# A change to a kernel

A Trainium2 kernel in raw Bass. Each change is traced through the code before it is run; then its result is given, and at the end why.

## The inputs

From the reference program:

~~~python
kernel_name = 'mk_macaron_d1_jaxref_r8_ea3fe9'
_drawn_inputs = setup_inputs
def setup_inputs(seed: int=0):
    np.random.seed(seed)
    _w = jnp.asarray
    def _L0_attn_setup():
        import jax, jax.numpy as jnp
        import numpy as np
        import math
        WINDOW = 64
        N_HEAD = 16
        key = jax.random.key(seed)
        ks = jax.random.split(key, 5)
        B, L, D = (2, 512, 128)
        s = 0.02
        return {'x': jax.random.normal(ks[0], (B, L, D), dtype=jnp.float32), 'Wq': jax.random.normal(ks[1], (D, D), dtype=jnp.float32) * s, 'bq': jnp.zeros((D,), jnp.float32), 'Wk': jax.random.normal(ks[2], (D, D), dtype=jnp.float32) * s, 'bk': jnp.zeros((D,), jnp.float32), 'Wv': jax.random.normal(ks[3], (D, D), dtype=jnp.float32) * s, 'bv': jnp.zeros((D,), jnp.float32), 'Wo': jax.random.normal(ks[4], (D, D), dtype=jnp.float32) * s, 'bo': jnp.zeros((D,), jnp.float32)}
    _L0_attn_in = _L0_attn_setup()
    def _L0_ffn_setup():
        import jax, jax.numpy as jnp
        import numpy as np
        B, L, D = (2, 128, 128)
        HID, E, K = (256, 8, 2)
        key = jax.random.key(seed)
        ks = jax.random.split(key, 4)
        std = 0.02
        return {'x': jax.random.normal(ks[0], (B, L, D), dtype=jnp.float32), 'router_scale': jnp.ones((D,), dtype=jnp.float32), 'router_w': jax.random.normal(ks[1], (D, E), dtype=jnp.float32) * std, 'gating_w': jax.random.normal(ks[2], (E, 2, HID, D), dtype=jnp.float32) * std, 'linear_w': jax.random.normal(ks[3], (E, HID, D), dtype=jnp.float32) * std, 'per_expert_scale': jnp.ones((E,), dtype=jnp.float32)}
    _L0_ffn_in = _L0_ffn_setup()
    _d = {'L0_attn_x': _L0_attn_in['x'], 'L0_attn_Wq': _L0_attn_in['Wq'], 'L0_attn_bq': _L0_attn_in['bq'], 'L0_attn_Wk': _L0_attn_in['Wk'], 'L0_attn_bk': _L0_attn_in['bk'], 'L0_attn_Wv': _L0_attn_in['Wv'], 'L0_attn_bv': _L0_attn_in['bv'], 'L0_attn_Wo': _L0_attn_in['Wo'], 'L0_attn_bo': _L0_attn_in['bo'], 'L0_ffn_router_scale': _L0_ffn_in['router_scale'], 'L0_ffn_router_w': _L0_ffn_in['router_w'], 'L0_ffn_gating_w': _L0_ffn_in['gating_w'], 'L0_ffn_linear_w': _L0_ffn_in['linear_w'], 'L0_ffn_per_expert_scale': _L0_ffn_in['per_expert_scale']}
    _x0 = _d['L0_attn_x']
    _d['L0_attn_x'] = jax.random.normal(jax.random.fold_in(jax.random.key(seed), 1), (16, 256, 128), dtype=_x0.dtype)
    del _x0
    return _d
def setup_inputs(seed=0):
    import zlib
    import numpy as np
    out = dict(_drawn_inputs(seed))
    spreads = {'L0_attn_bq': (0.0, 0.8),
     'L0_attn_bk': (0.0, 0.8),
     'L0_attn_bv': (0.0, 0.381),
     'L0_attn_bo': (0.0, 0.1),
     'L0_ffn_router_scale': (1.0, 0.6),
     'L0_ffn_per_expert_scale': (1.0, 0.6)}
    factors = {'L0_attn_Wq': 8.0,
     'L0_attn_Wk': 8.0,
     'L0_attn_Wv': 8.0,
     'L0_ffn_router_w': 8.0,
     'L0_ffn_gating_w': 8.0,
     'L0_ffn_linear_w': 8.0}
    for name, (base, spread) in spreads.items():
        noise = np.random.default_rng([zlib.crc32(name.encode()), seed]).standard_normal(out[name].shape)
        drawn = base * np.exp(spread * noise) if base else spread * noise
        out[name] = jnp.asarray(drawn.astype(out[name].dtype))
    for name, factor in factors.items():
        out[name] = (out[name] * factor).astype(out[name].dtype)
    return out
~~~

## The kernel

This version passes the check below. Parts that the changes do not touch are left out, as marked.

~~~python
from contextlib import ExitStack
import concourse.bass as bass
from concourse import mybir
F32 = mybir.dt.float32
I32 = mybir.dt.int32
U32 = mybir.dt.uint32
ALU = mybir.AluOpType
ACT = mybir.ActivationFunctionType
AX_X = mybir.AxisListType.X
P = 128
NSEQ, L, D = 16, 256, 128
T = NSEQ * L // P
TG = 4
GROUPS = T // TG
H, DH, W = 16, 8, 64
C = L // W
TS = L // P
# ... lines 18 to 21 left out
KINDS = 4
QRING = 6
KRING = 3
LEAD, TAIL = 8, 5
QUICK = 5
AT_OUT, AT_NEW, AT_OLD, AT_PX, AT_SUM, MOVED = 2 * 128, 3 * 128, 3 * 128 + 8, 3 * 128 + 24, 3 * 128 + 56, 3 * 128 + 64
# ... lines 28 to 31 left out
REGION = NSEQ * L + P
RING = 4
XRING = 2 * RING
SLOTS = -(-((NSEQ * L * TOPK + E * (P - 1)) // P) // XRING) * XRING
SPARE = SLOTS - NSEQ * L * TOPK // P + 1
DENSE = 0
ORDER = (1, 0, 2, 3, 4, 5, 6, 7)
# ... lines 39 to 45 stand in the diff
PARTS = 4
DIRECT = 2
BOUNDED = "computed on chip from counts that add up to the tokens"
SCALE = float(DH) ** -0.5
# ... lines 50 to 53 left out
class Steps:
    def __init__(self, eng, sem):
        self.eng, self.sem, self.base, self.n = eng, sem, 0, 0
# ... lines 57 to 65 left out
    def enter(self, index, first, per):
        self.outside = self.base + self.n
        self.base, self.n, self.per = self.outside + (index - first) * per, 0, per
# ... lines 69 to 71 left out
def macaron(nc, x, wq, bq, wk, bk, wv, bv, wo, bo, rscale, rw, experts, pes, consts, picks, out):
    xs = nc.dram_tensor("xs_rows", [ROWS, D + 1], F32, kind="Internal").ap()
    ys = nc.dram_tensor("ys_rows", [TOPK * NSEQ * L + FILLERS * P, D], F32, kind="Internal").ap()
    x_tiles = x.rearrange("(t p) d -> p t d", p=P)
    out_tiles = out.rearrange("(t p) d -> p t d", p=P)
    ys_tiles = ys[0:TOPK * NSEQ * L, :].rearrange("(c t p) d -> p c t d", c=TOPK, p=P)
    with ExitStack() as ctx:
        def sb(name, shape, dt=F32):
            return ctx.enter_context(nc.sbuf_tensor(name, shape, dt))
        def sem(name):
            return ctx.enter_context(nc.semaphore(name))
        X = sb("X", [P, T, D])
        EXP = sb("EXP", [P, E * EW])
        WQ, WK, WV = [sb(name, [P, D]) for name in ("WQ", "WK", "WV")]
        WO = sb("WO", [P, D + 2 * E])
        BQ, BK = sb("BQ", [P, 1]), sb("BK", [P, 1])
        BQS, TINY = sb("BQS", [P, 1]), sb("TINY", [P, 1])
# ... lines 89 to 95 left out
        for n in (P, P, P, HQ, E, E, E * (TG * GROUPS + 1), SLOTS * E, E * E, SLOTS, T, FILLERS):
            parts.append(CN[:, o:o + n])
            o += n
        IDN, BEFORE, ONES, HMASK, IOTA, REG0, KTH, SIOTA, TRI, SROW, TOKEN, FROW = parts
        PICKS = sb("PICKS", [P, picks.shape[1]])
        SEL = PICKS[:, 0:(KINDS + 2) * P].rearrange("p (v k) -> p v k", k=P)
        QS = sb("QS", [P, 2, L])
        QM = sb("QM", [P, QRING, 2, HQ, W])
        K = sb("K", [P, KRING, L])
# ... lines 105 to 107 left out
        MOP = [sb(f"MOP{i}", [P, MOVED]) for i in range(2)]
# ... lines 109 to 113 left out
        ALL, LN, RT = [{m: sb(f"{m}_{which}", [P, n]) for m in ("mean", "var", "vareps", "rstd", "msq", "stok", "shift", "scale")}
                       for which, n in (("all", T), ("ln", TG), ("rt", TG))]
        BST, BSTR = sb("BST", [P, T // PARTS, 6]), sb("BSTR", [P, TG, 6])
# ... lines 117 to 143 left out
        XA = sb("XA", [P, TG, D])
        XAT = sb("XAT", [P, L])
        PS = ctx.enter_context(nc.psum_tensor("PS", [P, 8, 512], F32))
        HPS = [PS[:, i, :] for i in range(2)]
        XTP = [PS[:, 2 + i, 0:P] for i in range(2)]
        YPS = [PS[:, 6 + i, 0:D] for i in range(2)]
        ABANK = [PS[:, i, :] for i in range(2)]
        BBANK = [PS[:, 2 + i, :] for i in range(HG)]
        M0, M1 = PS[:, 6, :], PS[:, 7, :]
        PAIRED, TOKENS = M1[:, 0:2 * P], M1[:, 2 * P:4 * P]
        EARLY, SETUP = PS[:, 4, :], PS[:, 5, :]
        TURNED, XR = XNT[:, 0:2 * P + E], XNT[:, 2 * P + E:2 * P + 3 * E]
        BOR = WO[:, D + E:D + 2 * E]
        ROUTER = [PS[:, 4, :], PS[:, 5, :], PS[:, 6, :]]
# ... lines 158 to 160 left out
        DY = PS[:, 7, :]
# ... lines 162 to 184 left out
        lnvar_ready, lnrstd_ready = sem("lnvar_ready"), sem("lnrstd_ready")
# ... lines 186 to 188 left out
        xa_ready, vx_done, xat_ready, v_ready = sem("xa_ready"), sem("vx_done"), sem("xat_ready"), sem("v_ready")
        vm_ready, vm_zeroed = [sem(f"vm_ready{i}") for i in range(KRING)], sem("vm_zeroed")
        qk_done, q_ready, k_ready, qm_ready = sem("qk_done"), sem("q_ready"), sem("k_ready"), sem("qm_ready")
        s23_done, r2_done, r3_done = sem("s23_done"), sem("r2_done"), sem("r3_done")
        m23_ready, m01_ready, mt_done, mt_ready = sem("m23_ready"), sem("m01_ready"), sem("mt_done"), sem("mt_ready")
# ... lines 194 to 200 stand in the diff
        dense_first, dense_second, dense_gelu = sem("dense_first"), sem("dense_second"), sem("dense_gelu")
        dense_gated, dense_down, dense_added = sem("dense_gated"), sem("dense_down"), sem("dense_added")
        stored, groups_sent, tiles_sent = sem("stored"), sem("groups_sent"), sem("tiles_sent")
# ... lines 204 to 206 left out
        def group(i, ahead):
            g, r = divmod(i + ahead, TG)
            return g if r == 0 and 0 <= g < GROUPS else None
        def part_tiles(h):
            return slice(h * T // PARTS, (h + 1) * T // PARTS)
        def blk(t):
            return 0 <= t < T
        def seq(s):
            return 0 <= s < NSEQ
        def two_halves(bank, v):
            return bank[:, v * P:(v + 1) * P].rearrange("p (a q) -> p a q", q=W)
        def moved(i):
            return [n for n, t in enumerate((i, i - 3, i - 4)) if blk(t)]
        def old_rows(i):
            return i // TS + 1 if i >= 0 and i % TS == 0 and seq(i // TS + 1) else None
# ... lines 222 to 229 left out
        def moves(i):
            return moved(i) or counted(i) is not None
        block = ctx.enter_context(nc.Block())
        @block.sync
        def _(sp):
            for h in range(PARTS):
                sp.dma_start(X[:, part_tiles(h), :], x_tiles[:, part_tiles(h), :]).then_inc(x_loaded[h], 16)
            for dst, src in ((CN, consts), (RS, rscale), (RW, rw), (PES, pes), (WQ, wq), (WK, wk), (WV, wv),
                             (BQ, bq), (BK, bk), (BV, bv), (BO, bo)):
# ... lines 239 to 271 left out
            def middle_values(s):
                sp.wait_ge(v_ready, s + 1)
                sp.dma_start(VM[0:W, s % KRING, 2, :], VM[W:P, s % KRING, 0, :]).then_inc(vm_ready[s % KRING], 16)
                sp.dma_start(VM[W:P, s % KRING, 2, :], VM[0:W, s % KRING, 1, :]).then_inc(vm_ready[s % KRING], 16)
# ... lines 276 to 299 left out
        def _(pool):
# ... lines 301 to 309 left out
            def router_scales(st, at, done):
                rstd, msq, stok, n = st["rstd"][:, at], st["msq"][:, at], st["stok"][:, at], at.stop - at.start
                pool.tensor_tensor(rstd, st["vareps"][:, at], NHALF[:, 0:n], ALU.pow).then_inc(rstd_ready, 1)
# ... lines 313 to 317 left out
            def exponentials(ph):
                pool.wait_ge(diff_ready, GROUPS * (ph + 1))
                some = slice(0 if ph else TG, T)
# ... lines 321 to 336 left out
            def results(ph):
# ... lines 338 to 342 left out
                for s in range(WRITTEN[ph] * XRING):
                    result(s // XRING, s % XRING)
                    if ph == 0 and s == 3:
                        attention_scales(DENSE)
                with pool.Fori(WRITTEN[ph], PHASE_SLOTS[ph] // XRING) as i:
# ... lines 348 to 354 left out
            def attention_scales(g):
                pool.wait_ge(lnvar_ready, g + 1)
                need(pool, xa_ready, 2 * g)
                step(pool.tensor_tensor(LN["rstd"][:, :], LN["vareps"][:, :], NHALF[:, 0:TG], ALU.pow))
                pool.tensor_tensor(SD[:, tiles(g)], LN["vareps"][:, :], LN["rstd"][:, :], ALU.mult)
                pool.tensor_tensor(LN["shift"][:, :], LN["mean"][:, :], LN["rstd"][:, :], ALU.mult)\
                    .then_inc(lnshift_ready, 1)
            def output_bias(g):
                pool.wait_ge(xa_ready, 2 * (g + 1))
# ... lines 364 to 366 left out
            def scales_of(g):
                pool.wait_ge(var_ready, PARTS + g + 1)
                pool.tensor_tensor(NEW[1][:, :, :], NEW[0][:, :, :], NHALF[:, 0:2 * TG].rearrange("p (k t) -> p k t", k=2),
                                   ALU.pow).then_inc(scale_ready, 1)
                pool.wait_ge(scale_ready, g + 1)
# ... lines 372 to 380 stand in the diff
                if (g := group(i, -8)) is not None and g < QUICK:
                    scales_of(g)
                for lag, parts in ((12, (0, 1)), (13, (2, 3))):
                    if (g := group(i, -lag)) is not None and g < QUICK:
# ... lines 385 to 388 left out
                for lag, parts in ((10, (0, 1)), (11, (2, 3))):
                    if (g := group(i, -lag)) is not None and QUICK <= g < GROUPS - 1:
# ... lines 391 to 396 left out
                if (g := group(i, -7)) is not None and QUICK <= g < GROUPS - 1:
                    scales_of(g)
                if group(i, -8) == GROUPS - 1:
# ... lines 400 to 406 left out
            for i in range(T + TAIL):
# ... lines 408 to 411 left out
        def _(pe):
            offsets = [pe.alloc_register(f"weight_offset{r}") for r in range(RING)]
            def transposes_of_router(k, place, bank):
                pe.wait_ge(xn_ready, TG * (k + 1))
                need(pe, xnt_ready, k)
                for i in range(TG):
                    ins = pe.transpose(bank[:, i * P:(i + 1) * P], XN[:, 0, place, i, 0:D], IDN)
                ins.then_inc(rt_done, 1)
            def logits(k, bank, rows=XNT):
                need(pe, lg_used, k)
                pe.wait_ge(xnt_ready, k + 1)
                for i in range(TG):
                    ins = pe.matmul(bank[:, i * E:(i + 1) * E], rows[:, i * P:(i + 1) * P], RWS[:, :],
                                    start=True, stop=True)
                ins.then_inc(lg_done, 1)
            def prefixes(k, bank, at, last):
# ... lines 428 to 431 left out
                pe.matmul(bank[:, at:at + n], BEFORE, IND[:, :, :].rearrange("p t e -> p (t e)"), start=True, stop=False)
                ins = pe.matmul(bank[:, at:at + n], ONES, BT[:, 0:TG, :].rearrange("p t e -> p (t e)"), start=False, stop=True)
                if last:
                    ins = pe.matmul(bank[:, at + n:at + n + E], ONES, BT[:, TG, :], start=True, stop=True)
                return ins
            def ffn(ph):
                b, n = FIRST[ph], PHASE_SLOTS[ph]
                pe.wait_ge(table_ready, ph + 1)
                def transpose_in(s, r, rounds):
                    pe.wait_ge(xs_in[r], 16 * (rounds + 1 + b // XRING))
                    pe.transpose(XTP[r % 2], XS[:, r, 0:D], IDN).then_inc(xt_done, 1)
# ... lines 443 to 473 left out
                for s in range(WRITTEN[ph] * XRING):
# ... lines 475 to 477 left out
                    if ph == 0 and s == 1:
                        pe.transpose(SETUP[:, 0:P], WO[:, 0:D], IDN)
                        pe.transpose(SETUP[:, P:2 * P], BO[:, :], IDN)
                        pe.matmul(SETUP[:, 2 * P:2 * P + E], ONES, RWS[:, :], start=True, stop=True).then_inc(wr_done, 1)
                    if ph == 0 and s == 7:
                        pe.wait_ge(rwc_ready, 1)
                        for m in range(2):
                            ins = pe.matmul(SETUP[:, m * E:(m + 1) * E], TURNED[:, m * P:(m + 1) * P], RWC[:, :],
                                            start=True, stop=True)
                        ins.then_inc(wr_done, 1)
# ... lines 488 to 497 stand in the diff
                for r in range(XRING):
                    step(n // XRING - 1, r)
            def old_logits(bank, at):
                for a in range(TS):
                    pe.matmul(bank[:, at + a * E:at + (a + 1) * E], XAT[:, a * P:(a + 1) * P], RWC[:, :], start=True, stop=True)
            def strip(a):
                return slice(a * ROWS32, (a + 1) * ROWS32)
            def window(t, a, v):
                first = max(t % TS * 2 + v // 2 - 1, 0) * W
                return K[strip(a), t // TS % KRING, first:first + 2 * W]
            def own_twice(t, a):
# ... lines 509 to 518 stand in the diff
            def less_max(t, a, v):
                pick = KINDS + v if t % TS == 0 and v < 2 else v
                return pe.matmul(BBANK[a][:, v * P:(v + 1) * P], SEL[strip(a), pick, :], MOP[t % 2][strip(a), 0:P], start=False, stop=True,
                                 skip_group_check=True)
            def round_one(i):
                j = i - 1
                if blk(j):
                    need(pe, p01_ready, j)
                if blk(i + 1):
                    pe.wait_ge(k_ready, (i + 1) // TS + 1)
                    pe.wait_ge(qm_ready, i + 2)
                    need(pe, m01_ready, i + 1)
                for v in range(KINDS):
                    if blk(j):
                        score_t(j, 0, v)
                        score_t(j, 1, v)
                    if blk(i + 1):
                        score(i + 1, 2, v)
                        ins = score(i + 1, 3, v)
                if blk(i + 1):
                    ins.then_inc(s23_done, 1)
            def round_two(i):
                j = i - 1
                if not blk(j):
# ... lines 543 to 545 left out
                for v in range(KINDS):
# ... lines 547 to 551 left out
            def round_three(i):
                j = i - 1
                if not (blk(j) or blk(i + 1)):
                    return
                if blk(i + 1):
                    pe.wait_ge(m23_ready, i + 2)
                for v in range(KINDS):
                    if blk(j):
                        less_max(j, 2, v)
                        ins = less_max(j, 3, v)
                    if blk(i + 1):
                        score(i + 1, 0, v)
                        ins = score(i + 1, 1, v)
# ... lines 565 to 594 stand in the diff
                for n in moved(i):
                    if n == 0:
                        ins = pe.transpose(M0[:, 0:P], MB[i % 2][:, :], IDN)
                    if n == 1:
                        pe.wait_ge(os_ready, i - 2)
                        ins = pe.transpose(M0[:, P:2 * P], OS[:, :, :].rearrange("p h v -> p (h v)"), IDN)
                    if n == 2:
                        pe.wait_ge(mt_ready, i)
                        ins = pe.matmul(M0[:, AT_OUT:AT_OLD], MOP[(i - 1) % 2][:, P:2 * P], WO[:, 0:D + E], start=True, stop=True)
                if (g := counted(i)) is not None:
                    ins = prefixes(len(SENT) + g, M0, AT_PX, g == GROUPS - 1)
                ins.then_inc(mt_done, 1)
            def to_tokens(t):
                pe.wait_ge(pvs_ready, t + 1)
                need(pe, os_ready, t)
                for b in range(2):
                    ins = pe.transpose(TOKENS[:, b * P:(b + 1) * P], PVS[:, b, :], IDN)
                ins.then_inc(to_done, 1)
            def values(t):
                s, a = t // TS, t % TS
                pe.wait_ge(p23_ready, t + 1)
                if a == 0:
                    pe.wait_ge(v_ready, s + 1)
                else:
                    pe.wait_ge(vm_ready[s % KRING], 16 * 2 * (s // KRING + 1))
                for b in range(2):
                    for second in range(2):
                        for r in (None,) if a == 0 else (0, 1):
                            w = 0 if a == 0 else 2 if r == 0 else 1
                            for h in range(HQ):
                                x = b * 2 * HQ + 2 * h + second
                                p = PT[t % 2][:, x // HQ, :].rearrange("p (r h q) -> p r h q", r=2, q=W)[:, :, x % HQ, :]
                                out = two_halves(PAIRED, b)[strip(h)]
                                if r is not None:
                                    p, out = p[:, r, :], out[:, r, :]
                                o = x * ROWS32 - second * HALF
                                v = VM[:, s % KRING, w, o:o + ROWS32]
# ... lines 632 to 634 left out
            def attend(i):
                round_one(i)
                stage_bank_free(i)
                if blk(i):
                    need(pe, m01_ready, i + 1)
                if moves(i):
                    small_moves(i)
                if blk(i - 2):
                    values(i - 2)
                round_two(i)
# ... lines 645 to 653 stand in the diff
            pe.matmul(M1[:, 0:D], BVB[:, :], WO[:, 0:D], start=True, stop=True).then_inc(bvo_done, 1)
            rows_bank, logits_bank, prefixes_bank = ROUTER
            def dense_gates(e, second):
# ... lines 657 to 660 left out
                for c in (2, 3) if second else (0, 1):
                    ins = pe.matmul(PS[:, c, :], EXP[:, e * EW + c * P:e * EW + (c + 1) * P], XD, start=True, stop=True)
# ... lines 663 to 696 left out
            pe.wait_ge(v_ready, 1)
            pe.wait_ge(xat_ready, 2)
            pe.wait_ge(wr_ready, 2)
# ... lines 700 to 706 stand in the diff
        def _(act):
            def router_rows(k, bank, rows):
                act.wait_ge(rt_done, k + 1)
                need(act, lg_done, k)
                act.copy(rows, bank).then_inc(xnt_ready, 1)
            def second_rows(place):
                act.copy(XN[:, 1, place, :, 0:D], XN[:, 0, place, :, 0:D]).then_inc(xn2_ready, 1)
            def ffn(ph):
                b, n = FIRST[ph], PHASE_SLOTS[ph]
                def rows(s, r):
                    act.wait_ge(xt_done, b + s + 1)
                    need(act, h_done, b + s - 1)
                    act.copy(XST[r % 2][:, :], XTP[r % 2]).then_inc(xst_ready, 1)
# ... lines 720 to 729 left out
                written = WRITTEN[ph] * XRING
                for s in range(written):
                    step(s, s % RING)
                    if ph == 0 and s == 2:
                        act.wait_ge(wr_done, 1)
                        act.copy(TURNED, SETUP[:, 0:2 * P + E]).then_inc(wr_ready, 1)
                    if ph == 0 and s == 9:
                        act.wait_ge(wr_done, 2)
# ... lines 738 to 744 stand in the diff
                with act.Fori(written // RING, n // RING - 1) as i:
                    for r in range(RING):
                        step(i * RING + r, r)
                for s in range(n - RING, n):
                    step(s, s % RING)
            def spread_values(s, bank):
                to = VM[:, s % KRING, 0:TS, :].rearrange("p a (x c) -> p (a x) c", c=ROWS32)[:, :, 0:DH]
                return act.copy(to, bank[:, 0:L].rearrange("p (x v) -> p x v", v=DH))
            def probabilities(t, half):
                return act.activation(PT[t % 2][:, 2 * half:2 * half + 2, :], PS[:, 2 + 2 * half:4 + 2 * half, :], ACT.Exp)
            def mask_queries(s):
                act.wait_ge(q_ready, s + 1)
                need(act, r2_done, TS * (s + 1) - QRING)
                first = TS * s % QRING
                for h in range(HQ):
                    ins = act.activation(QM[:, first:first + TS, :, h, :],
                                         QS[:, s % 2, :].rearrange("p (t r q) -> p t r q", t=TS, q=W),
                                         ACT.Identity, scale=HMASK[:, h:h + 1])
                ins.then_inc(qm_ready, TS)
            def stage(i, bank=M0):
                s, odd = (i + 1) // TS + 1, (i + 1) % TS
                if odd:
                    if seq(s) or seq(s + 1):
# ... lines 768 to 781 stand in the diff
                act.wait_ge(lnshift_ready, g + 1)
                for a in range(half * TG // 2, (half + 1) * TG // 2):
                    ins = normalised(XA[:, a, :], g * TG + a, LN, a)
                ins.then_inc(xa_ready, 1)
# ... lines 786 to 790 left out
            def attend(i):
                if moves(i):
                    act.wait_ge(mt_done, i + 1)
                    need(act, res_done, i - 5)
                    if i % TS == 0 and i > 0 and seq(i // TS):
                        act.wait_ge(xr_used, i // TS + 1)
                    lo = moved(i)[0] * P if moved(i) else AT_PX
                    hi = (moved(i)[-1] + 1) * P + (E if 2 in moved(i) else 0) if moved(i) else MOVED
                    if old_rows(i) is not None:
                        hi = AT_PX
# ... lines 801 to 809 stand in the diff
                    attention_rows(g, 1)
                if (g := group(i, -9)) is not None and g < QUICK:
                    router_inputs(g, 0)
                if (g := group(i, -10)) is not None and g < QUICK:
                    router_inputs(g, 1)
                if (g := group(i, -11)) is not None and g < QUICK:
                    act.wait_ge(xn_ready, TG * (GROUPS + g + 1))
                    second_rows(g)
                if (g := group(i, -8)) is not None and g >= QUICK:
# ... lines 819 to 822 left out
                if blk(i - 2):
                    act.wait_ge(pv_done, i - 1)
                    act.copy(PVS[:, :, :].rearrange("p b q -> p (b q)"), PAIRED).then_inc(pvs_ready, 1)
                if blk(i - 1):
                    act.wait_ge(r2_done, i)
                    probabilities(i - 1, 0).then_inc(p01_ready, 1)
# ... lines 829 to 834 stand in the diff
            act.wait_ge(act_step, 1)
            def first_rows(k):
                g = ORDER[k]
# ... lines 838 to 840 left out
            def dense_gate(e):
                act.wait_ge(dense_first, e + 1)
                need(act, dense_gated, e - 1)
                act.activation(DG[e % 2], PS[:, 0:2, :], ACT.Gelu_apprx_tanh).then_inc(dense_gelu, 1)
# ... lines 845 to 855 left out
            dense_gate(E - 1)
            ffn(0)
            act.wait_ge(act_step, 2)
# ... lines 859 to 865 stand in the diff
            act.wait_ge(cw_ready, 1)
            for g in range(DIRECT, GROUPS):
                act.wait_ge(results_in[g], 16 * TOPK)
# ... lines 869 to 871 left out
        def _(dve):
# ... lines 873 to 877 left out
            def moments(st, at, sign=1.0, bst=BST):
                n = at.stop - at.start
                m0, q0, m1, q1 = (bst[:, 0:n, i] for i in (1, 2, 4, 5))
                step.wait()
                step.later(dve.tensor_tensor(MSUM[:, 0:n], m0, m1, ALU.add))
                step.later(dve.tensor_tensor(MDIF[:, 0:n], m0, m1, ALU.subtract))
                step(dve.tensor_tensor(M2S[:, 0:n], q0, q1, ALU.add))
                step.later(dve.tensor_scalar(st["mean"][:, at], MSUM[:, 0:n], 0.5 * sign, None, ALU.mult))
                step(dve.scalar_tensor_tensor(out=MDIF[:, 0:n], in0=MDIF[:, 0:n], scalar=0.25, in1=MDIF[:, 0:n],
                                              op0=ALU.mult, op1=ALU.mult))
                step(dve.scalar_tensor_tensor(out=st["var"][:, at], in0=M2S[:, 0:n], scalar=1.0 / D, in1=MDIF[:, 0:n],
                                              op0=ALU.mult, op1=ALU.add))
                return dve.tensor_scalar(st["vareps"][:, at], st["var"][:, at], LN_EPS, None, ALU.add)
            def row_ids(g, place):
                for c in range(TOPK):
                    step.later(dve.tensor_scalar(XN[:, c, place, :, D].bitcast(U32), TOKEN[:, tiles(g)],
                                                 float(c * NSEQ * L), None, ALU.add))
# ... lines 895 to 901 left out
            def scale_sums(g):
                dve.wait_ge(scale_ready, g + 1)
                step.wait()
                step(dve.tensor_tensor(LGS[:, :, :], LGX[:, tiles(g), :],
                                       RT["scale"].unsqueeze(2).broadcast_to([P, TG, E]), ALU.mult))
            def old_sums(s, rows):
                dve.wait_ge(lnshift_ready, s * TS // TG + 1)
                for a in range(TS):
                    t = s * TS + a
# ... lines 911 to 915 left out
            def scale_logits(k, stok, bank):
                dve.wait_ge(lg_done, k + 1)
                dve.tensor_tensor(LGS[:, :, :], bank[:, 0:TG * E].rearrange("p (t e) -> p t e", e=E),
# ... lines 919 to 940 left out
            def rows_in_regions(k, g, place, before, last):
# ... lines 942 to 949 left out
                dve.tensor_reduce(IDX[:, place, :, :], OHP[:, :, :, :], AX_X, ALU.max).then_inc(idx_ready, 1)
                if not last:
                    step.later(dve.tensor_tensor(BT[:, 0, :], BT[:, TG - 1, :], IND[:, TG - 1, :], ALU.add))
            def weigh(ph):
                dve.wait_ge(exp_ready, ph + 1)
                step(dve.tensor_tensor(OHD[:, :, :], OH[:, :, :, :].rearrange("p c t e -> p (c t) e"),
                                       PES[:, :].unsqueeze(1).broadcast_to([P, TOPK * T, E]), ALU.mult))
                step(dve.tensor_reduce(PK[:, :], OHD[:, :, :], AX_X, ALU.add))
                step(dve.tensor_scalar(WZ[:, :], EX[:, :], 1.0, None, ALU.add))
                step(dve.reciprocal(WZ[:, :], WZ[:, :]))
                step(dve.scalar_tensor_tensor(out=CW[:, :, 0], in0=PK[:, 0:T], scalar=0.5, in1=WZ[:, :],
                                              op0=ALU.mult, op1=ALU.mult))
                step(dve.tensor_tensor(WZ[:, :], WZ[:, :], EX[:, :], ALU.mult))
                step(dve.scalar_tensor_tensor(out=CW[:, :, 1], in0=PK[:, T:2 * T], scalar=0.5, in1=WZ[:, :],
                                              op0=ALU.mult, op1=ALU.mult))
            def table(ph):
# ... lines 966 to 968 left out
                dve.tensor_copy(END[:, :], sums).then_inc(totals_read, 1)
                dve.wait_ge(totals_read, ph + 1)
# ... lines 971 to 975 left out
                step(dve.tensor_reduce(NT[:, :], cmp, AX_X, ALU.add))
# ... lines 977 to 979 left out
                step(dve.tensor_reduce(END[:, :], tri, AX_X, ALU.add))
# ... lines 981 to 983 left out
                step(dve.tensor_reduce(EID[:, :], slt, AX_X, ALU.add))
                step(dve.tensor_tensor(slt, slt, NT[:, :].unsqueeze(1).broadcast_to([P, SLOTS, E]), ALU.mult))
                step(dve.tensor_reduce(ST0[:, :], slt, AX_X, ALU.add))
# ... lines 987 to 997 left out
            def ffn(ph):
# ... lines 999 to 1013 left out
                def ffn_round(i):
                    for r in range(XRING):
                        s = i * XRING + r
                        fixed = isinstance(s, int)
                        if not (fixed and s + 1 >= n):
                            gate(s + 1, r + 1)
                        result(s, r, i)
                        if not (fixed and s + 3 >= n):
                            gate_columns(s + 3, r + 3)
# ... lines 1023 to 1028 stand in the diff
                            dve.wait_ge(wr_ready, 1)
                            dve.scalar_tensor_tensor(out=RWC[:, :], in0=TURNED[:, 2 * P:], scalar=-1.0 / D, in1=RWS[:, :],
                                                     op0=ALU.mult, op1=ALU.add).then_inc(rwc_ready, 1)
# ... lines 1032 to 1039 left out
                for i in range(WRITTEN[ph]):
                    ffn_round(i)
                with dve.Fori(WRITTEN[ph], n // XRING - 1) as i:
                    ffn_round(i)
                ffn_round(n // XRING - 1)
            def combine(g, c):
                dve.wait_ge(yg_in[c], 16 * g)
                step.wait()
                if c > 0:
                    dve.wait_ge(yg_used[0], g)
                for i in range(TG):
                    last = i == TG - 1
                    weighted_sum(g * TG + i, YG[:, c, i, :], c).then_inc(yg_used[c] if last else dve_step, 1)
                    step.n += not last
            def input_stats(g, half):
                if half == 0:
                    need(dve, lnshift_ready, g)
                else:
                    need(dve, yg_used[TOPK - 1], g)
                step.wait()
                for i in range(half * TG // 2, (half + 1) * TG // 2):
                    step.later(dve.bn_stats(BST[:, i, :], X[:, g * TG + i, :]))
# ... lines 1062 to 1064 left out
            def combine_last():
# ... lines 1066 to 1074 left out
                for g in range(GROUPS):
                    first_done = step.base + step.n
                    if g + 1 < GROUPS:
                        first_sums(g + 1)
# ... lines 1079 to 1087 stand in the diff
                step(dve.reciprocal(RD[:, :], o[:, :, DH]))
# ... lines 1089 to 1108 stand in the diff
                    largest_two(g)
# ... lines 1110 to 1120 stand in the diff
                    one_hot(g, last=g == GROUPS - 1)
                if i == 0:
                    dve.wait_ge(wr_ready, 2)
                    dve.wait_ge(xr_ready, 1)
                    old_sums(0, XR)
                if (s := old_rows(i)) is not None:
                    dve.wait_ge(mt_ready, i + 1)
                    old_sums(s, MOP[i % 2][:, AT_OLD:AT_PX])
                if (g := counted(i)) is not None:
# ... lines 1130 to 1132 left out
                    rows_in_regions(len(SENT) + g, g, g, MOP[i % 2][:, AT_PX:AT_SUM], g == GROUPS - 1)
                if blk(i - 4):
# ... lines 1135 to 1138 left out
                    step.later(dve.tensor_tensor(LGX[:, t, :], LGX[:, t, :], MOP[i % 2][:, AT_NEW:AT_OLD], ALU.add))
                    dve.tensor_tensor(X[:, t, :], X[:, t, :], MOP[i % 2][:, AT_OUT:AT_NEW], ALU.add).then_inc(res_done, 1)
# ... lines 1141 to 1144 left out
                if (g := group(i, -7)) is not None:
                    need(dve, shift_ready, g)
                    need(dve, xn_ready, TG * (GROUPS + g))
                    step(moments(RT, slice(0, TG), -1.0, BSTR))
# ... lines 1149 to 1153 left out
            for b in MB:
                step.later(dve.memset(b[:, :].rearrange("p (a c) -> p a c", c=ROWS32)[:, :, KINDS:KINDS + 1], 1.0))
            def part_stats(h):
                dve.wait_ge(x_loaded[h], 16)
                tiles_of_part = part_tiles(h)
                for i in range(T // PARTS):
                    step.later(dve.bn_stats(BST[:, i, :], X[:, tiles_of_part.start + i, :]))
                moments(ALL, tiles_of_part).then_inc(var_ready, 1)
            def first_rows(k):
                g = ORDER[k]
                dve.wait_ge(rstd_ready, g * PARTS // GROUPS + 1)
                for i in range(TG):
                    t = g * TG + i
                    normalise(XN[:, 0, g, i, 0:D], t, ALL, slice(t, t + 1)).then_inc(xn_ready, 1)
            def part_shifts(h):
                at = part_tiles(h)
                dve.wait_ge(rstd_ready, h + 1)
                dve.scalar_tensor_tensor(out=ALL["shift"][:, at], in0=ALL["mean"][:, at], scalar=-1.0, in1=ALL["rstd"][:, at],
# ... lines 1172 to 1193 left out
            def dense_weights():
                dve.wait_ge(dense_exp, 1)
                at, n = tiles(DENSE), TG
                e = EX[:, at]
                step(dve.tensor_scalar(WZ[:, 0:n], e, 1.0, None, ALU.add))
                step(dve.reciprocal(WZ[:, 0:n], WZ[:, 0:n]))
                step(dve.tensor_tensor(DW[:, :, :], OH[:, 0, at, :], WZ[:, 0:n].unsqueeze(2).broadcast_to([P, n, E]), ALU.mult))
                step(dve.tensor_tensor(WZ[:, 0:n], WZ[:, 0:n], e, ALU.mult))
                step(dve.tensor_tensor(DA[:, :, :], OH[:, 1, at, :], WZ[:, 0:n].unsqueeze(2).broadcast_to([P, n, E]), ALU.mult))
# ... lines 1203 to 1205 left out
            def dense_gated_rows(e):
                dve.wait_ge(dense_second, e + 1)
                dve.wait_ge(dense_gelu, e + 1)
                dve.tensor_tensor(DV[e % 2], PS[:, 2:4, :], DG[e % 2], ALU.mult).then_inc(dense_gated, 1)
# ... lines 1210 to 1236 left out
                dense_rows(k)
            table(0)
            for k in range(GROUPS, E + 2):
# ... lines 1240 to 1248 stand in the diff
            ffn(1)
            weigh(1)
            dve.sem_inc(cw_ready, 1)
            combine_last()
def kernel(L0_attn_x, L0_attn_Wq, L0_attn_bq, L0_attn_Wk, L0_attn_bk, L0_attn_Wv, L0_attn_bv, L0_attn_Wo,
# ... lines 1254 to 1264 left out
    pick = np.zeros((P, KINDS + 2, P))
    for v in range(KINDS + 2):
        pick[part % ROWS32 == v % KINDS, v, :] = 1.0
    pick[part % ROWS32 == KINDS, KINDS:, W:] = MASKED
    picks = pick.reshape(P, -1).astype(np.float32)
    consts = np.concatenate([
# ... lines 1271 to 1274 left out
        np.tile(np.arange(SLOTS), (P, 1)), part[:, None] + np.arange(T) * P,
        part[:, None] + TOPK * NSEQ * L + np.arange(FILLERS) * P], axis=1).astype(np.float32)
    arrays = dict(
        x=np.asarray(L0_attn_x).reshape(NSEQ * L, D),
        wq=np.asarray(L0_attn_Wq).T, bq=np.asarray(L0_attn_bq).reshape(P, 1),
        wk=np.asarray(L0_attn_Wk).T, bk=np.asarray(L0_attn_bk).reshape(P, 1),
        wv=np.asarray(L0_attn_Wv).T, bv=np.asarray(L0_attn_bv).reshape(P, 1),
        wo=np.asarray(L0_attn_Wo).T, bo=rows(L0_attn_bo),
# ... lines 1283 to 1288 left out
    out = nc.dram_tensor("out", (NSEQ * L, D), F32, kind="ExternalOutput").ap()
    macaron(nc, out=out, **aps)
    r = run_bass_kernel_spmd(nc, [arrays], core_ids=[0])
    return np.asarray(r.results[0]["out"]).reshape(NSEQ, L, D)
~~~

## The check

Each version is built for the chip and then run in the instruction-level simulator with its race detector on. The run must end, and the outputs must be finite and agree with the reference within bounds. A version can fail by a data race, a semaphore race, a deadlock, NaN or inf, wrong values, a read of memory that it has not written, or a refusal by the build. The simulator fills memory that was never written with NaN and refuses most reads of bytes that still belong to an earlier tile. The race detector takes semaphore waits and drains, with what follows from them, as order. Queue order serves between TensorE's matmuls and transposes, except in the row-tile case below; on another engine it does not order a compute instruction's write after an earlier compute instruction's read, whatever the distance. It also counts as data races, when nothing orders them, two engines on one PSUM bank and 32-partition quadrant, reads included; two matmuls from different row tiles of one tiling mode into one bank and quadrant; and two Pool instructions in which different Q7 cores both read or both write the same 16 partitions, the cores being counted from each operand's start partition. A wait on an engine's compute instruction covers its earlier compute instructions. Most reads of SBUF or PSUM bytes last written under another tensor's name are refused, padding included.

## Change 1, to the kernel above

~~~diff
--- before.py
+++ after.py
@@ -39,7 +39,7 @@
 SENT = tuple(g for g in ORDER if g != DENSE)
 PHASE_SLOTS = (-(-((len(SENT) * TG * P * TOPK + E * (P - 1)) // P) // XRING) * XRING, SLOTS)
 FIRST = (0, PHASE_SLOTS[0])
-WRITTEN = (2, 1)
+WRITTEN = (3, 1)
 SENDS = (16 * TG * TOPK * len(SENT), 16 * TG * TOPK * (len(SENT) + GROUPS))
 ROWS = E * REGION + SPARE * P
 FILLERS = E + SPARE
@@ -194,7 +194,7 @@
         p01_ready, p23_ready, pv_done, pvs_ready = sem("p01_ready"), sem("p23_ready"), sem("pv_done"), sem("pvs_ready")
         to_done, os_ready, res_done = sem("to_done"), sem("os_ready"), sem("res_done")
         picks_loaded = sem("picks_loaded")
-        totals_read = sem("totals_read")
+        totals_read, third_done = sem("totals_read"), sem("third_done")
         wr_done, wr_ready, rwc_ready, xr_ready, xr_used = [sem(n) for n in ("wr_done", "wr_ready", "rwc_ready", "xr_ready", "xr_used")]
         scale_ready = sem("scale_ready")
         shifts_ready, dense_exp = sem("shifts_ready"), sem("dense_exp")
@@ -372,9 +372,10 @@
                 pool.tensor_tensor(RT["shift"][:, :], RT["mean"][:, :], RT["rstd"], ALU.mult).then_inc(shift_ready, 1)
             def attend(i):
                 if i == 0:
-                    attention_scales(1)
                     output_bias(0)
-                if (g := group(i, 7)) is not None:
+                if i in (1, 2):
+                    attention_scales(i)
+                if i > 2 and (g := group(i, 7)) is not None:
                     attention_scales(g)
                 if i > 0 and (g := group(i, 1)) is not None:
                     output_bias(g)
@@ -488,10 +489,19 @@
                     if ph == 0 and s == 12:
                         pe.wait_ge(xat_ready, 1)
                         old_logits(SETUP, 2 * E)
-                    if ph == 0 and s in (10, 12, 14):
+                    if ph == 0 and s in (10, 12, 14, 16):
                         i = s // 2 - 9
                         stage_bank_free(i)
                         stage(i, EARLY)
+                    if ph == 0 and s == 18:
+                        pe.wait_ge(k_ready, 2)
+                        pe.wait_ge(qm_ready, 1)
+                        pe.wait_ge(wr_ready, 2)
+                        pe.wait_ge(xr_ready, 1)
+                        first_scores(2).then_inc(s23_done, 1)
+                    if ph == 0 and s == 20:
+                        pe.wait_ge(m23_ready, 1)
+                        first_scores(0).then_inc(r3_done, 1)
                 with pe.Fori(WRITTEN[ph], n // XRING - 1) as i:
                     for r in range(XRING):
                         step(i, r)
@@ -509,10 +519,15 @@
                 return K[strip(a), t // TS % KRING, 0:W].unsqueeze(1).broadcast_to([ROWS32, 2, W])
             def queries(t, a, v):
                 return QM[strip(a), t % QRING, v // 2, v % 2 * 2:v % 2 * 2 + 2, :].rearrange("p h q -> p (h q)")
-            def score(t, a, v):
+            def score(t, a, v, banks=ABANK):
                 if t % TS == 0 and v // 2 == 0:
-                    return pe.matmul(two_halves(ABANK[a % 2], v), queries(t, a, v), own_twice(t, a), start=True, stop=True)
-                return pe.matmul(ABANK[a % 2][:, v * P:(v + 1) * P], queries(t, a, v), window(t, a, v), start=True, stop=True)
+                    return pe.matmul(two_halves(banks[a % 2], v), queries(t, a, v), own_twice(t, a), start=True, stop=True)
+                return pe.matmul(banks[a % 2][:, v * P:(v + 1) * P], queries(t, a, v), window(t, a, v), start=True, stop=True)
+            def first_scores(a):
+                for v in range(KINDS):
+                    score(0, a, v, (EARLY, SETUP))
+                    ins = score(0, a + 1, v, (EARLY, SETUP))
+                return ins
             def score_t(t, a, v):
                 return pe.matmul(BBANK[a][:, v * P:(v + 1) * P], window(t, a, v), queries(t, a, v), start=(v == 0), stop=False,
                                  skip_group_check=True)
@@ -565,30 +580,45 @@
                 ins.then_inc(r3_done, 1)
             def stage_bank_free(i):
                 s, odd = i // TS + 1, i % TS
-                if odd:
+                if i == 1:
+                    pe.wait_ge(v_ready, 2)
+                elif i == 2:
+                    pe.wait_ge(xat_ready, 3)
+                elif odd:
                     if seq(s + 1):
                         pe.wait_ge(xat_ready, s + 2)
                     elif seq(s):
                         pe.wait_ge(v_ready, s + 1)
                 elif seq(s):
                     pe.wait_ge(k_ready, s + 1)
+            def third_rows():
+                pe.wait_ge(xa_ready, 3)
+                for a in range(TS):
+                    ins = pe.transpose(M0[:, L + a * P:L + (a + 1) * P], XA[:, a, :], IDN)
+                ins.then_inc(third_done, 1)
+            def queries_and_keys(s, bank=M0):
+                pe.wait_ge(xat_ready, s + 1)
+                pe.matmul(bank[:, 0:L], WQ[:, :], XAT[:, :], start=True, stop=True)
+                pe.matmul(bank[:, L:2 * L], WK[:, :], XAT[:, :], start=True, stop=True).then_inc(qk_done, 1)
             def stage(i, bank=M0):
                 s, odd = (i + 1) // TS + 1, (i + 1) % TS
                 if odd:
+                    if i == 2:
+                        pe.wait_ge(k_ready, 3)
                     if seq(s):
                         for a in range(TS):
                             ins = pe.matmul(bank[:, a * P:(a + 1) * P], XAT[:, a * P:(a + 1) * P], WV[:, :],
                                             start=True, stop=True)
-                    if seq(s + 1):
+                    if seq(s + 1) and i != 0:
                         pe.wait_ge(xa_ready, s + 2)
                         for a in range(TS):
                             ins = pe.transpose(bank[:, L + a * P:L + (a + 1) * P], XA[:, (s + 1) * TS % TG + a, :], IDN)
                     if seq(s) or seq(s + 1):
                         ins.then_inc(vx_done, 1)
+                elif i == 1:
+                    third_rows()
                 elif seq(s):
-                    pe.wait_ge(xat_ready, s + 1)
-                    pe.matmul(bank[:, 0:L], WQ[:, :], XAT[:, :], start=True, stop=True)
-                    pe.matmul(bank[:, L:2 * L], WK[:, :], XAT[:, :], start=True, stop=True).then_inc(qk_done, 1)
+                    queries_and_keys(s, bank)
             def small_moves(i):
                 if old_rows(i) is not None:
                     old_logits(M0, AT_OLD)
@@ -645,9 +675,14 @@
                 round_three(i)
                 if moves(i):
                     pe.wait_ge(mt_ready, i + 1)
-                stage(i)
+                if i == 2:
+                    queries_and_keys(2)
+                else:
+                    stage(i)
                 if blk(i - 2):
                     to_tokens(i - 2)
+                if i == 2:
+                    stage(i)
             pe.wait_ge(w_loaded, 16 * WEIGHT_LOADS)
             pe.wait_ge(consts_set, 1)
             pe.wait_ge(bv_spread, 1)
@@ -700,7 +735,7 @@
             pe.wait_ge(xr_ready, 1)
             pe.wait_ge(yo_ready, PHASE_SLOTS[0])
             pe.wait_ge(picks_loaded, 16)
-            for i in range(-1, T + TAIL):
+            for i in range(T + TAIL):
                 attend(i)
             ffn(1)
         @block.scalar
@@ -738,7 +773,7 @@
                         act.copy(WO[:, D:D + 2 * E], SETUP[:, 0:2 * E]).then_inc(wr_ready, 1)
                     if ph == 0 and s in (7, 8):
                         attention_rows(DENSE, s - 7)
-                    if ph == 0 and s in (11, 13, 15):
+                    if ph == 0 and s in (11, 13, 15, 17):
                         stage((s - 1) // 2 - 9, EARLY)
                     if ph == 0 and s == 13:
                         act.copy(XR, SETUP[:, 2 * E:4 * E]).then_inc(xr_ready, 1)
@@ -768,14 +803,19 @@
                         act.wait_ge(vx_done, s + 2)
                     if seq(s):
                         spread_values(s, bank).then_inc(v_ready, 1)
-                    if seq(s + 1):
+                    if seq(s + 1) and i != 0:
                         act.copy(XAT[:, :], bank[:, L:2 * L]).then_inc(xat_ready, 1)
+                elif i == 1:
+                    act.wait_ge(third_done, 1)
+                    act.copy(XAT[:, :], bank[:, L:2 * L]).then_inc(xat_ready, 1)
                 elif seq(s):
-                    act.wait_ge(qk_done, s + 1)
-                    act.activation(QS[:, s % 2, :], bank[:, 0:L], ACT.Identity, bias=BQS[:, :], scale=SCALE)\
-                        .then_inc(q_ready, 1)
-                    act.activation(K[:, s % KRING, :], bank[:, L:2 * L], ACT.Identity, bias=BK[:, :]).then_inc(k_ready, 1)
-                    mask_queries(s)
+                    queries_and_keys(s, bank)
+            def queries_and_keys(s, bank=M0):
+                act.wait_ge(qk_done, s + 1)
+                act.activation(QS[:, s % 2, :], bank[:, 0:L], ACT.Identity, bias=BQS[:, :], scale=SCALE)\
+                    .then_inc(q_ready, 1)
+                act.activation(K[:, s % KRING, :], bank[:, L:2 * L], ACT.Identity, bias=BK[:, :]).then_inc(k_ready, 1)
+                mask_queries(s)
             def normalised(dst, t, st, a):
                 return act.activation(dst, X[:, t, :], ACT.Identity, bias=st["shift"][:, a:a + 1], scale=st["rstd"][:, a:a + 1])
             def attention_rows(g, half):
@@ -801,9 +841,6 @@
                     if counted(i) is not None:
                         hi = MOVED if counted(i) == GROUPS - 1 else AT_SUM
                     act.copy(MOP[i % 2][:, lo:hi], M0[:, lo:hi]).then_inc(mt_ready, 1)
-                if i == 0:
-                    attention_rows(1, 0)
-                    attention_rows(1, 1)
                 if (g := group(i, 5)) is not None:
                     attention_rows(g, 0)
                 if i > 0 and (g := group(i, 4)) is not None:
@@ -829,6 +866,11 @@
                 if blk(i - 1):
                     act.wait_ge(r3_done, i + 2)
                     probabilities(i - 1, 1).then_inc(p23_ready, 1)
+                if i == 1:
+                    attention_rows(1, 0)
+                    attention_rows(1, 1)
+                if i == 2:
+                    queries_and_keys(2)
                 stage(i)
             act.wait_ge(w_loaded, 16 * WEIGHT_LOADS)
             act.mul(BQS[:, :], BQ[:, :], SCALE).then_inc(act_step, 1)
@@ -859,7 +901,6 @@
             act.activation(TINY[:, :], BQ[:, :], ACT.Exp).then_inc(act_step, 1)
             act.wait_ge(act_step, 3)
             act.wait_ge(vm_zeroed, 2)
-            stage(-1)
             for i in range(T + TAIL):
                 attend(i)
             ffn(1)
@@ -1023,6 +1064,12 @@
                         if ph == 0 and fixed and s < 2:
                             dve.wait_ge(dense_added, TG * E)
                             input_stats(DENSE, s)
+                        if ph == 0 and fixed and s == 19:
+                            dve.wait_ge(s23_done, 1)
+                            maxima(0, 2, 4).then_inc(m23_ready, 1)
+                        if ph == 0 and fixed and s == 21:
+                            dve.wait_ge(r3_done, 1)
+                            maxima(0, 0, 4).then_inc(m01_ready, 1)
                         if ph == 0 and fixed and s == 2:
                             moments(LN, slice(0, TG), -1.0).then_inc(lnvar_ready, 1)
                         if ph == 0 and fixed and s == 3:
@@ -1079,9 +1126,9 @@
                     dve.wait_ge(dve_step, first_done)
                     for i in range(TG):
                         weighted_sum(g * TG + i, XN[:, 1, g, i, 0:D], 1).then_inc(combined, 1)
-            def maxima(t, first):
+            def maxima(t, first, at=0):
                 out = MB[t % 2][:, first * ROWS32:(first + 2) * ROWS32].rearrange("p (a c) -> p a c", a=2)[:, :, 0:KINDS]
-                return dve.tensor_reduce(out, PS[:, 0:2, :].rearrange("p a (v k) -> p a v k", k=P), AX_X, ALU.max, negate=True)
+                return dve.tensor_reduce(out, PS[:, at:at + 2, :].rearrange("p a (v k) -> p a v k", k=P), AX_X, ALU.max, negate=True)
             def divide(t):
                 dve.wait_ge(to_done, t + 1)
                 o = TOKENS.rearrange("p (h c) -> p h c", c=HALF)
@@ -1089,20 +1136,16 @@
                 dve.tensor_tensor(OS[:, :, :], o[:, :, 0:DH], RD[:, :].unsqueeze(2).broadcast_to([P, H, DH]),
                                   ALU.mult).then_inc(os_ready, 1)
             def attend(i):
-                if blk(i):
+                if blk(i) and i > 0:
                     dve.wait_ge(r3_done, i + 1)
                     maxima(i, 0).then_inc(m01_ready, 1)
                 if blk(i - 3):
                     divide(i - 3)
-                if i == 0:
-                    combine(1, 0)
-                    combine(1, 1)
-                    input_stats(1, 0)
-                    input_stats(1, 1)
-                    moments(LN, slice(0, TG), -1.0).then_inc(lnvar_ready, 1)
+                if i == 2:
+                    combine(2, 0)
                 if i > 0 and (g := group(i, 8)) is not None:
                     combine(g, 0)
-                if (g := group(i, 7)) is not None:
+                if i > 2 and (g := group(i, 7)) is not None:
                     input_stats(g, 0)
                 if (g := chosen(i)) is not None:
                     scale_sums(g)
@@ -1110,11 +1153,18 @@
                 if blk(i + 1):
                     dve.wait_ge(s23_done, i + 2)
                     maxima(i + 1, 2).then_inc(m23_ready, 1)
-                if (g := group(i, 8)) is not None:
-                    if i == 0:
-                        combine(g, 0)
+                if i == 0:
+                    weigh(0)
+                if i in (1, 2):
+                    if i == 1:
+                        combine(1, 0)
+                    combine(i, 1)
+                    input_stats(i, 0)
+                    input_stats(i, 1)
+                    moments(LN, slice(0, TG), -1.0).then_inc(lnvar_ready, 1)
+                if i > 0 and (g := group(i, 8)) is not None:
                     combine(g, 1)
-                if (g := group(i, 7)) is not None:
+                if i > 2 and (g := group(i, 7)) is not None:
                     input_stats(g, 1)
                     moments(LN, slice(0, TG), -1.0).then_inc(lnvar_ready, 1)
                 if (g := chosen(i)) is not None:
@@ -1240,9 +1290,6 @@
                 dense_sums(k)
                 dense_rows(k)
             ffn(0)
-            dve.wait_ge(s23_done, 1)
-            maxima(0, 2).then_inc(m23_ready, 1)
-            weigh(0)
             for i in range(T + TAIL):
                 attend(i)
             table(1)
~~~

### Trace

1. Hunks in order.
 - `WRITTEN = (3, 1)`: phase 0 unrolls 24 slots instead of 16, on PE, ACT, DVE and Pool.
 - New semaphore `third_done`.
 - Pool `attend`: `attention_scales(1)` at i=1 and `(2)` at i=2, instead of 1 at i=0 and `group(i, 7)` at i=1.
 - PE `ffn`: stage at s=16 (i=-1); `first_scores(2)` at s=18 and `first_scores(0)` at s=20, into banks 4 and 5.
 - PE `score` gains `banks`; `stage_bank_free`, `third_rows`, `queries_and_keys` and `stage` change for i=0,1,2.
 - PE loop starts at 0.
 - ACT: stage at s=17, `third_done` wait, `queries_and_keys(2)` at i=2, `attention_rows(1)` moved to i=1.
 - DVE: maxima of tile 0 inside `ffn` at s=19 and s=21; `weigh(0)` at attend i=0; combine and statistics of groups 1 and 2 at i=1, 2.

2. Early stages. PE s=10,12,14,16 gives i=-4,-3,-2,-1; ACT s=11,13,15,17 gives the same. At i=-4, (i+1)//2+1 = -1+1 → (-3)//2=-2, so s=-1, odd=1: seq(0) holds, transposing rows of sequence 0. i=-3: s=0, odd=0: q/k of sequence 0, qk_done 1. i=-2: s=0, odd: values of 0, transpose of sequence 1 (xa rows 2,3), vx_done 2. i=-1: s=1, even: q/k of sequence 1, qk_done 2. `xat_ready` is 2 after i=-2. The wait `xat_ready >= s+1 = 2` fits.

3. Bank freedom at s=16: `stage_bank_free(-1)` has s=-1//2+1=0, odd=1: seq(1), so `xat_ready >= 2`. EARLY (bank 4) was last read by ACT's XAT copy of i=-2, at s=15. Closed.

4. Does the ACT q/k at s=17 stall? `mask_queries(1)` needs `r2_done >= 2*2-6 = -2`: no wait. `k_ready` is 2, `qm_ready` is 4, `q_ready` is 2 after it. PE at s=18 waits `k_ready >= 2` (bank 4 read by K is finished, so bank 4 is free), `qm_ready >= 1`, `wr_ready >= 2`, `xr_ready >= 1` (SETUP's bank 5 read for XR done). All earlier ACT work is at s≤17. ACT `step(18)` cannot block ACT's s=17, as that precedes it. No cycle.

5. Row tiles: `score(0, 2, ...)` goes to banks[0], `score(0, 3)` to banks[1]. Strips 2 and 3 are different row tiles in different banks. Then `first_scores(0)` uses strips 0 and 1 in the same banks after `m23_ready >= 1`, which follows DVE's read. Before strip 2 in bank 4 came the q/k matmuls of full rows, drained via k_ready. Closed. Later writers of banks 4 and 5: `score_t(0, 2/3)` into BBANK 2, 3, that is `PS[:, 4]` and `PS[:, 5]`, at round two/three. Those need DVE's m01 maxima of banks 4 and 5 finished.

6. DVE order: s=19 waits `s23_done >= 1`; PE issues it at its s=18. PE at its later slots waits on DVE's gating of earlier slots; DVE's gate of s+1=20 precedes result(19) and needs PE's slot 20 gate matmuls. Does PE's s=20 hook `m23_ready >= 1` come after or before PE issues slot 21? The hook follows the step in s=20. DVE's block at r of s=19 sits after gate(20), result(19), gate_columns(22). Existing pattern: PE s=1 issues SETUP, ACT s=2; PE s=7 waits `rwc_ready`, which DVE makes at s=3. Here PE at s=20 has issued the gates of slot 20, and DVE runs gate_columns at s+3. The slack for m23 is one slot: DVE s=19 finishing vs PE s=20. gate_columns(s+3) takes weight columns, presumably without a read of PSUM. The printed lines do not decide this; DVE s=19's gate(20) is one ahead, which PE step(20) or earlier must issue. result(19) needs PE down projection of 19, at step 20 or before if PE is pipelined one behind. PE's step(20) precedes the hook, so gates of 20 and result of 19 are plausible.

7. Start of attend. Counts: `s23_done` 1, `m23_ready` 1, `r3_done` 1, `m01_ready` 1 at the loop. Formerly PE's i=-1 did round_one(-1): s23_done 1; round_three(-1): waits `m23_ready >= 1`, r3_done 1; stage(-1). All replaced. moves(-1) concerned `moved(-1)`: blk(-1), blk(-4) and blk(-5) all false, so no mt_done. Same counts.

8. PE i=0: round_one(0): j=-1, score(1, 2/3) into ABANK banks 0, 1 after `m01_ready >= 1`. Banks 0 and 1 held ffn HPS; `yo_ready >= PHASE_SLOTS[0]` covers those readers as before. `stage_bank_free(0)`: s=1, k_ready≥2, satisfied early: it frees M0 (bank 6). Bank 6 previously held YPS[0], read before yo_ready. small_moves(0) writes M0 transposes of MB[0]: needs `m01_ready >= 1`, which with the one-wait rule covers m23 too, both DVE.
 MB: DVE ones memset in `step.later`, earlier on the queue.

9. `old_logits(M0, AT_OLD)` at i=0: old_rows(0)=1, uses XAT of sequence 1; XAT holds sequence 1 (xat_ready 2) until the next overwrite, formerly stage(0), now stage(1). `first_scores` waits `wr_ready >= 2`. XAT readable: PE waits `xat_ready >= 2` in its prologue. ACT copies at i=0 with `hi = AT_PX`. 

10. PE stage(0): s=1, odd: i=0 so V of sequence 1 only, to bank 6, after `mt_ready >= 1`. vx_done: counts -4→1, -2→2, 0→3. ACT stage(0): waits `vx_done >= s+2 = 3`, spread_values(1), v_ready 2. No transposes, xat_ready stays 2. PE stage(1): s=2, even, `third_rows`: `stage_bank_free(1)` waits `v_ready >= 2`, frees M0 for small moves. third_rows waits `xa_ready >= 3`, transposing `XA[:, 0..1]`, rows of sequence 2 (group 1 half 0: xa_ready counts group 0 as 1, 2; group 1 as 3, 4). ACT `attention_rows(1, 0)` at i=1 precedes ACT stage(1). Good: M0 columns 256..511 against small moves at i=1: ACT read those after mt_done and PE waited `mt_ready >= 2`. XAT rewriting on ACT after `third_done`; earlier XAT readers on PE (V of 1, old_logits of 1) come before third_done. Closed. xat_ready 3.

11. ACT at i=1: before `attention_rows(1)` come waits mt_done 2, `r2_done >= 1`, `r3_done >= 3`: PE round_three(1) yields r3_done 3 (initial 1, i=0 → 2, i=1 → 3). round_three(1) waits `m23_ready >= 3`; DVE maxima(2, 2) at i=1 gives 3, before combine(1). PE round_two(1) for t=0 is fine. So ACT reaches attention_rows(1), which waits `lnshift_ready >= 2`. Pool `attention_scales(1)` at i=1 waits `lnvar_ready >= 2` and `xa_ready >= 2`. DVE at i=1 after maxima: combine(1,0), combine(1,1), stats, moments, lnvar_ready 2. combine waits `yg_in[c] >= 16`, sent by SP. `input_stats(1, 0)` needs `lnshift_ready >= 1`; half 1 needs `yg_used[1] >= 1`. combine(1,1) precedes it.

12. combine's count scheme: `yg_in[c] >= 16*g`, `yg_used` increments per g. SP loads YG for group g+1 after yg_used; ahead count unchanged in order: 1c0, 1c1, then 2c0 at DVE i=2 early, 2c1 later at i=2. `group(i, 8)` at i=1..2 is divmod(9,4)=(2,1), None; i=4 gives g=3. Formerly group 2 came at i=0. SP's loop is left out; if it is a count-driven sequence with waits on yg_used, no issue. weigh(0) moved from before the loop to i=0, before combine(1) at i=1. CW is written by weigh, then read by combine(1) after step.wait. weigh(0) also reads EX and OH; `exponentials` and `chosen` groups rewrite them: chosen at i=0 not yet. Good.

13. i=2. Pool attention_scales(2): needs lnvar 3 and `xa_ready >= 4`. It overwrites LN after xa_ready 4; DVE moments(2) overwrites `LN["mean"]` after `lnshift_ready >= 2` in input_stats(2, 0). Good. `step(tensor_tensor rstd...)` waits for xa.
 xa 4 comes from ACT i=1 attention_rows(1, 1), which needs XA[2..3] free: its need line is left out at the head, of form vx_done. Its previous content was sequence 1, transposed at vx_done 2. Group 1 half 0 overwrites sequence 0's rows at vx_done 1. If the need is by vx_done 2*g+half or thereabouts, vx_done is 3 by then: need(vx_done, 3)?

14. Vx counting. Formerly sequence s transposes incremented vx_done to s+1. The natural need for XA slot (g, half) is sequence 2(g-1)+half, i.e. vx_done ≥ 2g-1+half: g=1: 1, 2. For g=2 half 0: sequence 2's rows, now read by third_rows with third_done, not vx_done 3. vx_done 3 now comes at stage(0) without those transposes. ACT `attention_rows(2, 0)`: `group(i, 5)` = 2 at i=3. ACT waited `third_done >= 1` at i=1, so ACT itself is ordered after it. Closed.

15. i=2 on PE: stage_bank_free(2) `xat_ready >= 3`; moves; then `queries_and_keys(2)` into M0 after mt_ready 3; then to_tokens(0); then `stage(2)`: s=2, odd: waits `k_ready >= 3`, V of 2, and transposes of sequence 3 with `xa_ready >= 4`. ACT at i=2: PVS after pv_done, probabilities, then queries_and_keys(2): `qk_done >= 3`, mask_queries(2) needs `r2_done >= 0`; then stage(2): `vx_done >= 4`: PE 4th increment. Right.
 PE's i=3 round_one needs `k_ready >= (4)//2+1=3`, `qm_ready >= 5`: 6. Round one at i=2 needs `k_ready >= 2`, qm 4: met. Round one at i=1 for tile 2: `(2)//2+1 = 2`, qm_ready≥3. Here i=1, t=2 is sequence 1 (TS=2): right. Tile 4 at i=3 is sequence 2.

16. old_rows(2)=2 at i=2: old_logits on XAT of sequence 2, xat_ready 3 waited by stage_bank_free(2), before stage(2) overwrites. DVE old_sums(2, MOP[0]) at i=2 waits `lnshift_ready >= 2*2//4+1 = 2`: Pool's i=1. Met. old_sums reads LN["shift"], "rstd" or SD of group 1; Pool's i=2 scales wait lnvar 3, DVE's later. In DVE i=2 the order is combine(2, 0), maxima(3), then combine(2,1) and moments(2), with lnvar increment: old_sums sits after, in the final part of attend.

17. That is the question: at i=2, does DVE `old_sums(2, ...)` after `moments(LN)` of group 2 read LN values of group 1? Formerly at i=1 group 2's moments ran before old_sums(2) at i=2 as well, so old_sums uses stable per-tile data (SD and saved rows). Values that old order tolerated are tolerated here. old_sums(3) at i=4 needs lnshift 2.
 DVE i=2 old_sums waits `mt_ready >= 3`, ACT i=2 early. Closed.

18. ACT i=1 stall against DVE i=1: DVE i=1 maxima(1,0) waits r3_done 2; fine. PE i=1 third_rows waits ACT's rows, which wait Pool and DVE i=1; none wait on PE i=2. `output_bias(0)` at Pool i=0 waits `xa_ready >= 2`; X group 0 is not combined again in `attend`.

19. Weighing. The riskiest access is PE's bank 4/5 score writes during the ffn and DVE's reads there; `k_ready`, `xr_ready`, `m23_ready` close the writes. Reuse by `score_t(0, 2..)` comes after `m01_ready`. The Exp table and `QM`, `K` reads are covered. `picks_loaded` and `vm_zeroed` waits stay. The residual risk is the slot slack of step 6 and whether PHASE_SLOTS//8 exceeds 3; SLOTS is 72, phase 0 about 72 or less, so the loop remains. No fault stands; the forecast is a pass.

Verdict before the run: it passes the check (chance of passing: 72 in 100).

### Result

The version read memory that it had not written, or went out of bounds.

~~~text
RuntimeError: Attempt to read data for psum tensor PS (id: 1) accessed memory that's partially uninitialized
~~~

## Trying a fix

The message names PS and a partially unwritten read; it gives no bank or columns. The likely read is ACT's `act.copy(MOP[i % 2][:, lo:hi], M0[:, lo:hi])` at i=0. There `moved(0)` is [0] and `old_rows(0)` is 1, so `lo` is 0 and `hi` is `AT_PX` = 408. PE's small moves write only columns 0..127 (the transpose of MB) and 392..407 (`old_logits` at `AT_OLD`). Before the change, `stage(-1)` had filled all 512 columns of M0 with queries and keys. The change sends it to EARLY, bank 4, so columns 128..391 of bank 6 have no printed full writer. The repair tried here is to read only the two written pieces. From i=1 on, `stage(0)` fills 0..255 and `third_rows` 256..511, so the wide copy at i=2 is covered. Splitting the copy at i=0 keeps the earlier stage intact.

~~~diff
--- before.py
+++ after.py
@@ -841,4 +841,7 @@
                     if counted(i) is not None:
                         hi = MOVED if counted(i) == GROUPS - 1 else AT_SUM
+                    if i == 0:
+                        act.copy(MOP[0][:, 0:P], M0[:, 0:P])
+                        lo = AT_OLD
                     act.copy(MOP[i % 2][:, lo:hi], M0[:, lo:hi]).then_inc(mt_ready, 1)
                 if (g := group(i, 5)) is not None:
~~~

At i=0 ACT now reads columns 0..127 and 392..407, both written before `mt_done` 1. `mt_ready` still rises once, on the second copy, and a wait on it covers the first. The skipped columns of MOP[0] have no printed reader before later copies rewrite them. No semaphore count or space changes. What remains is a later race or count error in the moved groups, whose SP loads are left out, that this stop had hidden. Chance of passing: 80 in 100.

The patched version passed the check.

The run confirms that the kernel with both narrow copies passes the check; it was not run on a chip. The two versions differ only in which columns of `M0` the copy at i=0 reads, so the pass bears out what the try calls likely: the read of the skipped columns raised the message. The patch cures the fault: the copy no longer reads columns 128 to 391 at i=0. It adds no wait and takes back no line of the change; its price is one more ACT instruction.

## Why change 1 failed

The rule that decides the case is the simulator's tracking of written PSUM, stated in the check: a read that spans columns no instruction has written is refused, even if nobody uses them.

Before the change the two matmuls of `stage(-1)`, `bank[:, 0:L]` and `bank[:, L:2 * L]`, ran on `M0` ahead of `attend(0)` and protected the wide copy.

On a chip the copy would only move leftover PSUM data into `MOP[0]` columns that nothing uses before i = 2 rewrites them, so only the checker objects.

The trace in hindsight. Step 9 is where the trace failed. It ends "ACT copies at i=0 with `hi = AT_PX`" and never sets the columns read against the columns written. Step 8 recorded that bank 6 "previously held YPS[0]" and used this only for ordering, though `YPS` is `PS[:, 6 + i, 0:D]`, 128 columns. The same step is wrong that the wait on `k_ready` "frees M0 (bank 6)": after the change `k_ready` 2 follows ACT's reads of `EARLY`, bank 4, and what orders the reuse of bank 6 is the wait on `yo_ready`. Step 7 declared the removed `stage(-1)` "All replaced" from semaphore counts alone; its writes to `M0` were not replaced.

The range `lo:hi` and the default `bank=M0` against the new `stage(i, EARLY)` at s = 16 show before any run that the gap is unfilled, apart from what left-out lines may write.

Step 2 garbles its arithmetic: for i = -4 the sum is (-3)//2 + 1 = -1; its result s = -1 is right. Step 13 ends on a guessed `need(vx_done, 3)`. The printed lines show no such wait: `attention_rows` opens with `act.wait_ge(lnshift_ready, g + 1)`, and what protects `XA[2..3]` is ACT's own wait for `vx_done` 2 in the stage at i = -2. Step 6's slack question was left open; the patched version's pass shows no deadlock there in the simulator.

To carry over. When a stage is moved to another PSUM bank, list every later read of the old bank that spans more columns than its own writers fill, since the removed stage may have been what initialised the gap.
